# A change to a kernel

A Trainium2 kernel in raw Bass. Each change is traced through the code before it is run; then its result is given, and at the end why.

## The inputs

The reference program's inputs, by name, type and shape:

~~~text
x: float32 [8, 112, 512]
ctx_2048: float32 [8, 375, 512]
mask_Bx1xSxS2_ff0: float32 [8, 1, 112, 375]
L0_xattn_ln1_scale: float32 [512]
L0_xattn_ln1_offset: float32 [512]
L0_xattn_wq1: float32 [512, 2048]
L0_xattn_bq1: float32 [2048]
L0_xattn_wk1: float32 [512, 2048]
L0_xattn_bk1: float32 [2048]
L0_xattn_wv1: float32 [512, 2048]
L0_xattn_bv1: float32 [2048]
L0_xattn_wo1: float32 [2048, 512]
L0_xattn_bo1: float32 [512]
L0_xattn_bias_k1: float32 [1, 1, 16, 128]
L0_xattn_bias_v1: float32 [1, 1, 16, 128]
L0_xattn_ln2_scale: float32 [512]
L0_xattn_ln2_offset: float32 [512]
L0_xattn_wq2: float32 [512, 2048]
L0_xattn_bq2: float32 [2048]
L0_xattn_wk2: float32 [512, 2048]
L0_xattn_bk2: float32 [2048]
L0_xattn_wv2: float32 [512, 2048]
L0_xattn_bv2: float32 [2048]
L0_xattn_wo2: float32 [2048, 512]
L0_xattn_bo2: float32 [512]
L0_xattn_bias_k2: float32 [1, 1, 16, 128]
L0_xattn_bias_v2: float32 [1, 1, 16, 128]
L0_xattn_ln_mlp_scale: float32 [512]
L0_xattn_ln_mlp_offset: float32 [512]
L0_xattn_w_fc1: float32 [512, 2048]
L0_xattn_b_fc1: float32 [2048]
L0_xattn_w_fc2: float32 [2048, 512]
L0_xattn_b_fc2: float32 [512]
L1_xattn_Wq: float32 [512, 512]
L1_xattn_bq: float32 [512]
L1_xattn_Wk: float32 [512, 128]
L1_xattn_bk: float32 [128]
L1_xattn_Wv: float32 [512, 128]
L1_xattn_bv: float32 [128]
L1_xattn_Wo: float32 [512, 512]
L1_xattn_bo: float32 [512]
L1_xattn_gamma: float32 [512]
L1_xattn_beta: float32 [512]
~~~

## The kernel

This version passes the check below. Parts that the changes do not touch are left out, as marked.

~~~python
from contextlib import ExitStack
import numpy as np
import concourse.bass as bass
from concourse import mybir
from concourse.alu_op_type import AluOpType as ALU
F32 = mybir.dt.float32
F32R = mybir.dt.float32r
ACT = mybir.ActivationFunctionType
AX = mybir.AxisListType
P = 128
B, S, D = 8, 112, 512
T = 375
T1 = T + 1
C = D // P
LAYERS = 2
H, HD = 16, 128
G = 4
HG = H // G
TILES = [(0, 128), (128, 128), (256, T1 - 256)]
NT = len(TILES)
F = 2048
MG = F // D
FT = D // P
KV, HS = 8, 16
J = 4
# ... lines 26 to 28 left out
HB = B // 2
SETS = LAYERS * G
BODIES = SETS * B
MLP_BLOCK = SETS * 4
LAST_BLOCK = MLP_BLOCK + 2 * MG
# ... lines 34 to 36 left out
CREDIT = 8
# ... lines 38 to 40 left out
P_BK, P_BIASK, P_LAYER = 0, H, 2 * H
P_NORM = LAYERS * P_LAYER
P_FC1 = P_NORM + 3 * 2 * C
P_BK1 = P_FC1 + F // P
P_ALL = P_BK1 + 1
def build(nc, x_d, ctx_d, mask_d, w_d, wkv_d, par_d, pick_d, rows_d, wrow_d, gb_d, out_d, stop_after=None):
    st = ExitStack()
    with st:
# ... lines 49 to 52 left out
        def f32(ap):
            return ap.bitcast(F32)
# ... lines 55 to 57 left out
        hT = sb("hT", [P, C, B, S])
        w_split = sb("w_split", [P, 4, 2, 4 * D], F32R)
# ... lines 60 to 63 left out
        at = [sum(sizes[:i]) for i in range(6)]
        ctx_s = arena_r[:, at[0]:at[1]].rearrange("p (s l c t) -> p s l c t", s=2, l=2, c=C)
        hb_s = arena_r[:, at[1]:at[2]].rearrange("p (l c q) -> p l c q", l=2, c=C)
        qT_s = arena_r[:, at[2]:at[3]].rearrange("p (l h q) -> p l h q", l=2, h=HG)
        kT_s = arena_r[:, at[3]:at[4]].rearrange("p (s l t) -> p s l t", s=2, l=2)
        oT_s = arena_r[:, at[4]:at[5]].rearrange("p (l h q) -> p l h q", l=2, h=HG)
        half_ctx = at[1] // 2
        hm_s = arena_r[:, half_ctx:half_ctx + 2 * C * B * S].rearrange("p (l c n) -> p l c n", l=2, c=C)
        g_s = w_split[:, 2:4].rearrange("p k l n -> p (k l n)")[:, 0:2 * FT * B * S].rearrange(
            "p (l f n) -> p l f n", l=2, f=FT)
        kbias_s = sb("kbias_s", [P, 2, H], F32R)
        v_all = sb("v_all", [P, 2 * NT * D])
        v_sb = v_all[:, :].rearrange("p (s i n) -> p s i n", s=2, i=NT)
# ... lines 77 to 81 left out
        gelu = v_sb[:, 0, 0:2, 0:HB * S]
# ... lines 83 to 94 left out
        own = w_split[:, 2:4].rearrange("p k l n -> p (k l n)")
        sizes = [KV * T1, PAIRS * J * S, 2 * C * P, PICK]
        at = [sum(sizes[:i]) for i in range(5)]
        kh_all = own[:, at[0]:at[1]].rearrange("p (k t) -> p k t", k=KV)
        qh_all = own[:, at[1]:at[2]].rearrange("p (c j q) -> p c j q", c=PAIRS, j=J)
        wk1_s = own[:, at[2]:at[3]].rearrange("p (l c n) -> p l c n", l=2, c=C)
        pick = own[:, at[3]:at[4]]
        VW = NT * KV * 2 * HS
        v_wide = v_all[:, 0:2 * VW].rearrange("p (s i k n) -> p s i k n", s=2, i=NT, k=KV)
        PT = NT * J * S
        raw = w_raw[:, :, :].rearrange("p s n -> p (s n)")
        hT_flat = hT[:, :, :, :].rearrange("p c b q -> p (c b q)")
        free = [raw[:, 2 * C * P:2 * C * P + PT], raw[:, 2 * C * P + PT:2 * C * P + 2 * PT], hT_flat[:, 0:PT],
                hT_flat[:, PT:2 * PT], v_all[:, 2 * VW:2 * VW + PT]]
# ... lines 109 to 129 left out
        by_pe = {n: sem(n) for n in ("q_mm", "qt_mm", "k_mm", "s_mm", "t_mm", "pv_mm", "v_mm", "y_mm", "ht_mm",
                                     "fc1_mm", "fc2_mm", "vc_mm", "kc_mm", "s1_mm", "t1_mm", "pv1_mm",
                                     "pick_mm", "z_mm")}
        by_act = {n: sem(n) for n in ("w_hi", "ctx_hi", "hb_hi", "qt_hi", "k_hi", "exp_done", "pt_out", "o_hi", "root",
                                      "ht_even", "hm_hi", "gelu_done", "g_hi", "k1_hi", "exp1", "pt1_out", "qh_out", "z_out", "z_wide", "pick_out")}
        by_dve = {n: sem(n) for n in ("w_lo", "ctx_lo", "hb_lo", "q_out", "qt_lo", "k_lo", "max_done", "z_inv", "p_norm",
                                      "v_out", "o_lo", "y_add", "ln_step", "row_step", "hn_out", "ht_odd", "kbias", "hm_lo", "g_lo",
                                      "vc_out", "k1_lo", "rmax1", "nmax1", "z1_inv", "pt1_odd", "o_norm", "m_add", "fin")}
        by_pool = {n: sem(n) for n in ("k_col", "v_row", "bo_add", "pool_step", "wide_zero", "x_taken", "kh_out")}
        q_mm, qt_mm, k_mm, s_mm, t_mm, pv_mm, v_mm, y_mm, ht_mm, fc1_mm, fc2_mm, vc_mm, kc_mm, s1_mm, t1_mm, pv1_mm, pick_mm, z_mm = by_pe.values()
        (w_hi, ctx_hi, hb_hi, qt_hi, k_hi, exp_done, pt_out, o_hi, root, ht_even, hm_hi, gelu_done, g_hi, k1_hi, exp1,
         pt1_out, qh_out, z_out, z_wide, pick_out) = by_act.values()
        (w_lo, ctx_lo, hb_lo, q_out, qt_lo, k_lo, max_done, z_inv, p_norm, v_out, o_lo, y_add, ln_step, row_step, hn_out, ht_odd,
         kbias, hm_lo, g_lo, vc_out, k1_lo, rmax1, nmax1, z1_inv, pt1_odd, o_norm, m_add, fin) = by_dve.values()
        k_col, v_row, bo_add, pool_step, wide_zero, x_taken, kh_out = by_pool.values()
# ... lines 145 to 147 left out
        def settle(eng):
            eng.sem_inc(waited, 1)
        def w_of(kind, lo):
            return w_split[:, kind, lo, :].rearrange("p (c n) -> p c n", c=4)
        WV, WQ, WK, WO = range(4)
        W1, W2 = 0, 1
# ... lines 154 to 156 left out
        def _(sp):
# ... lines 158 to 167 left out
            with sp.Fori(0, LAYERS) as lay:
                sp.wait_ge(bo_add, lay * B + CREDIT)
                sp.dma_start(bo_bc[:, :], rows_d[lay, :].partition_broadcast(S)).then_inc(bo_loaded, 16)
                with sp.Fori(0, G) as g:
                    w = lay * G + g
# ... lines 173 to 184 left out
            if stop_after == "L0":
# ... lines 186 to 188 left out
                for s in range(2):
                    sp.wait_ge(ctx_loaded[s], 16 * (BODIES // 2 + 1))
                    sp.wait_ge(w_loaded[s], 16 * (MLP_BLOCK // 2 + 1))
                return
            sp.wait_ge(bo_add, LAYERS * B + CREDIT)
            sp.dma_start(bo_bc[:, :], rows_d[LAYERS, :].partition_broadcast(S)).then_inc(bo_loaded, 16)
            with sp.Fori(0, MG) as m:
                for j in range(2):
                    sp.wait_ge(w_lo, 4 * (MLP_BLOCK + 2 * m + j + 1) + CREDIT)
                    sp.dma_start(w_raw[:, j, :], w_d[MLP_BLOCK + 2 * m + j + 2]).then_inc(w_loaded[j], 16)
            sp.wait_ge(bo_add, (LAYERS + 1) * B + CREDIT)
            sp.dma_start(bo_bc[:, :], rows_d[LAYERS + 1, :].partition_broadcast(S)).then_inc(bo_loaded, 16)
# ... lines 201 to 205 left out
            sp.wait_ge(hm_lo, 2 * C + CREDIT)
            sp.dma_start(pick_raw, pick_d).then_inc(pick_loaded, 16)
            def keys_of(i):
                sp.wait_ge(k1_lo, i + 1 + CREDIT)
                for k in range(KV):
                    kv = ORDER[k]
                    sp.wait_ge(kh_out, KV * i + k - 1 + CREDIT)
                    for part in range(4):
                        first = kv % 2 * 4 * HS + part * HS
                        sp.dma_start(k_rows[k % 2][first:first + HS, :], f32(kh_s[kv * HS:(kv + 1) * HS, part % 2, 1:T1])
# ... lines 216 to 218 left out
            with sp.Fori(0, B // 2 - 1) as t:
                for bb in range(2):
                    i = 2 * t + bb
                    sp.wait_ge(vc_mm, i + 1 + CREDIT)
                    settle(sp)
# ... lines 224 to 235 left out
        def _(pool):
# ... lines 237 to 244 left out
            def add_bias_rows(times):
                pool.wait_ge(bo_loaded, (times + 1) * 16)
                for b in range(B):
                    pool.wait_ge(hn_out, times * B + b + 1 + CREDIT)
                    pool.tensor_tensor(x_sb[:, b, :], x_sb[:, b, :], bo_bc[:, :], ALU.add).then_inc(bo_add, 1)
            def body(n, bb, g):
                pool.wait_ge(v_out, NT * n + 1 + CREDIT)
                settle(pool)
                pool.tensor_copy(v_sb[0:1, bb, 0, :], wrow[0:1, 2, :]).then_inc(v_row, 1)
                for h in range(HG):
                    pool.wait_ge(s_mm, HG * n + h - 1 + CREDIT)
                    settle(pool)
                    pool.tensor_copy(kT_s[:, h % 2, :, 0:1], f32(kbias_s[:, :, bass.ds(g * HG + h, 1)])).then_inc(k_col, 1)
            with pool.Fori(0, LAYERS) as lay:
                add_bias_rows(lay)
                pool.wait_ge(kbias, 2 * lay + 2 + CREDIT)
                settle(pool)
                with pool.Fori(0, G) as g:
                    w = lay * G + g
                    pool.wait_ge(wrow_loaded, (w + 1) * 16)
                    settle(pool)
                    with pool.Fori(0, B // 2) as bp:
                        for bb in range(2):
                            body(w * B + bp * 2 + bb, bb, g)
# ... lines 269 to 278 stand in the diff
                pool.wait_ge(ht_mm, (LAYERS + 1) * B + b + CREDIT)
                settle(pool)
                pool.tensor_copy(xb_sb.unsqueeze(1), x_sb[:, bass.ds(b, 1), :]).then_inc(x_taken, 1)
# ... lines 282 to 289 stand in the diff
                pool.tensor_tensor(ctx_s[:, slot, 1, :, 1:T1], ctx_raw[:, slot], f32(ctx_s[:, slot, 0, :, 1:T1]),
                                   ALU.subtract).then_inc(ctx_lo, 1)
            def keys_out(i, ks, ctxs):
                for k in ks:
                    kv = ORDER[k]
                    rows = slice(kv % 2 * 4 * HS, (kv % 2 + 1) * 4 * HS)
                    if kv % 2:
                        pool.wait_ge(kh_out, KV * i + k + CREDIT)
                        pool.wait_ge(ctx_lo, BODIES + ctxs + CREDIT)
                    pool.wait_ge(rows_loaded[k % 2], 64 * (KV // 2 * i + k // 2 + 1) + CREDIT)
                    if i is not FIRST:
                        pool.wait_ge(s1_mm, J * (KV * (i - 1) + k + 1) + CREDIT)
                    settle(pool)
                    pool.tensor_copy(kh_all[rows, kv, 1:T1], k_rows[k % 2][rows, :]).then_inc(kh_out, 1)
                if KV - 1 in ks:
                    pool.wait_ge(kh_out, KV * (i + 1) + CREDIT)
            context_lo(1, 1)
            keys_out(FIRST, range(KV), 2)
            take_x(1)
            with pool.Fori(0, B // 2 - 1) as t:
                for bb in range(2):
                    i = 2 * t + bb
                    take_x(i + 2)
                    keys_out(i + 1, range(0, 4), i + 2)
                    context_lo(i + 2, bb)
                    keys_out(i + 1, range(4, KV), i + 3)
            keys_out(B - 1, range(KV), B)
        @block.scalar
        def _(act):
            credit(act, by_act)
            def split_block(kind, slot, loads, chunks=range(4)):
                act.wait_ge(w_loaded[slot], loads * 16)
                for c in chunks:
                    cols = slice(c * D, (c + 1) * D)
                    act.activation(w_split[:, kind, 0, cols], w_raw[:, slot, cols], ACT.Copy).then_inc(w_hi, 1)
            def split_context(n, slot, loads):
                act.wait_ge(ctx_loaded[slot], 16 * loads)
                act.wait_ge(k_mm, HG * (n - 1) + CREDIT)
                act.activation(ctx_s[:, slot, 0, :, 1:T1], ctx_raw[:, slot], ACT.Copy).then_inc(ctx_hi, 1)
            def split_h(n, b):
                act.wait_ge(q_mm, n + CREDIT)
                settle(act)
                act.activation(hb_s[:, 0], hT[:, :, b, :], ACT.Copy).then_inc(hb_hi, 1)
            def key_hi(n, h, lay, g):
                act.wait_ge(k_mm, HG * n + h + 1 + CREDIT)
                act.wait_ge(s_mm, HG * n + h - 1 + CREDIT)
                settle(act)
# ... lines 337 to 348 left out
                act.wait_ge(pv_mm, HG * (n + 1) + CREDIT)
                act.wait_ge(y_mm, n + CREDIT)
                act.activation(oT_s[:, 0], o_ps[:, 0:HG * S].rearrange("p (h q) -> p h q", h=HG),
                               ACT.Copy).then_inc(o_hi, 1)
            def queries_hi(n, bk, scale):
                act.wait_ge(qt_mm, n + 1 + CREDIT)
                act.activation(qT_s[:, 0], bk[:, 0:HG * S].rearrange("p (h q) -> p h q", h=HG), ACT.Copy,
                               scale=scale).then_inc(qt_hi, 1)
            def body(n, bb, b, lay, g, w, loads, last=False, last_group=False):
                split_context(n + 1, 1 - bb, loads)
                if last:
                    act.wait_ge(v_mm, NT * (n + 1) + CREDIT)
                    split_block(WV, 0, 2 * w + 3)
                key_hi(n, 0, lay, g)
                queries_hi(n, b_ps, SCALE0)
                key_hi(n, 1, lay, g)
                if not last_group:
                    split_h(n + 1, 0 if last else b + 1)
                exps(n, 0)
                key_hi(n, 2, lay, g)
# ... lines 369 to 387 stand in the diff
                        cols = a_ps[:, c * S:(c + 1) * S]
                        if par_at is None:
                            act.activation(hT[:, c, 2 * i, :], cols, ACT.Copy).then_inc(ht_even, 1)
                        else:
                            act.activation(hT[:, c, 2 * i, :], cols, ACT.Identity,
                                           scale=par[:, bass.ds(par_at + c, 1)],
# ... lines 394 to 400 stand in the diff
                    t = w * (B // 2) + bp
                    for bb in range(2):
                        body(2 * t + bb, bb, 2 * bp + bb, lay, g, w, t + 1 + bb)
                t = w * (B // 2) + B // 2 - 1
                for bb in range(2):
# ... lines 406 to 435 stand in the diff
                        k = half * FT + f
                        cols = slice(half * HB * S, (half + 1) * HB * S)
                        act.wait_ge(fc1_mm, 2 * FT * m + k + 1 + CREDIT)
                        act.wait_ge(g_lo, 2 * FT * m + k - 1 + CREDIT)
                        settle(act)
                        act.activation(gelu[:, k % 2, :], bank[k % 4][:, 0:HB * S], ACT.Gelu,
                                       bias=par[:, bass.ds(P_FC1 + m * FT + f, 1)]).then_inc(gelu_done, 1)
                        act.wait_ge(gelu_done, 2 * FT * m + k + 1 + CREDIT)
                        act.activation(g_s[:, 0, f, cols], gelu[:, k % 2, :], ACT.Copy).then_inc(g_hi, 1)
                split_block(W1, 0, MLP_BLOCK // 2 + m + 2)
                act.wait_ge(fc2_mm, B * (m + 1) + CREDIT)
                split_block(W2, 1, MLP_BLOCK // 2 + m + 2)
            act.wait_ge(wkv_loaded, 16)
            act.wait_ge(fc2_mm, MG * B + CREDIT)
            act.activation(wk1_s[:, 0].rearrange("p c n -> p (c n)"), wkv_raw[:, 0].rearrange("p c n -> p (c n)"),
                           ACT.Copy).then_inc(w_hi, 1)
            act.wait_ge(pick_loaded, 16)
            act.activation(pick, pick_raw, ACT.Copy).then_inc(pick_out, 1)
            def split_context1(i, slot, loads):
                act.wait_ge(ctx_loaded[slot], 16 * loads)
                act.wait_ge(kc_mm, i - 1 + CREDIT)
                act.activation(ctx_s[:, slot, 0, :, 1:T1], ctx_raw[:, slot], ACT.Copy).then_inc(ctx_hi, 1)
            def input_hi(i):
                act.wait_ge(ht_mm, (LAYERS + 1) * B + i + 1 + CREDIT)
# ... lines 460 to 481 left out
            def sums_wide(i, slot, last):
                act.wait_ge(z1_inv, i + 1 + CREDIT)
                act.wait_ge(qt_mm, BODIES + i + (1 if last else 2) + CREDIT)
# ... lines 485 to 505 left out
            def body1(i, slot, loads, last):
                if last:
                    for k in range(2, KV):
                        step(i, slot, k, following=k + 1 < KV)
                    sums_wide(i, slot, last)
# ... lines 511 to 520 left out
                step(i, slot, 7, late=lambda: sums_wide(i, slot, last), soon=lambda: picked_out(i + 1, 2))
# ... lines 522 to 539 left out
            norm(LAYERS + 1)
        @block.tensor
        def _(pe):
# ... lines 543 to 551 left out
            def values(n, i, slot, w, part=None):
                first, rows = TILES[i]
# ... lines 554 to 559 left out
                mm = product(out[0:rows, :], [
                    (lambda l, c=c: ctx_s[:, slot, l, c, first:first + rows], lambda l, c=c: w_of(WV, l)[:, c, :])
# ... lines 562 to 573 left out
            def keys(n, h, slot):
                pe.wait_ge(k_lo, HG * n + h - 1 + CREDIT)
                product(k_ps[h % 2][:, 0:T1], [
                    (lambda l, c=c: w_of(WK, l)[:, c, h * P:(h + 1) * P], lambda l, c=c: ctx_s[:, slot, l, c, :])
# ... lines 578 to 604 left out
            def body(n, bb, w, last=False, last_group=False):
                nxt = w + 1 if last else w
# ... lines 607 to 609 left out
                queries(n, WQ)
# ... lines 611 to 623 left out
                if not last_group:
# ... lines 625 to 628 left out
                if not last_group:
# ... lines 630 to 632 left out
                if not last_group:
                    values(n + 1, 2, 1 - bb, nxt, range(0, 1))
                head_out(n, 3, bb)
                if not last_group:
                    values(n + 1, 2, 1 - bb, nxt, range(1, C))
                pe.wait_ge(w_lo, 16 * w + 16 + CREDIT)
                if not last_group:
                    pe.wait_ge(v_out, NT * (n + 1) + 2 + CREDIT)
                project(n, WO)
            def turn_input(times):
                for b in range(B):
                    pe.wait_ge(hn_out, times * B + b + 1 + CREDIT)
                    if b % 2:
                        pe.wait_ge(ht_odd, C * (times * B // 2 + b // 2) + CREDIT)
                    else:
                        pe.wait_ge(ht_even, C * (times * B // 2 + b // 2) + CREDIT)
# ... lines 649 to 652 left out
            def group(w, last_group):
# ... lines 654 to 656 left out
                for bb in range(2):
                    body(w * B + B - 2 + bb, bb, w, bb == 1, bb == 1 and last_group)
            with pe.Fori(0, LAYERS) as lay:
                w = lay * G
                values(w * B, 0, 0, w)
                pe.wait_ge(y_add, w * B + CREDIT)
                values(w * B, 1, 0, w)
                values(w * B, 2, 0, w)
                pe.wait_ge(v_out, NT * (w * B + 1) + CREDIT)
                turn_input(lay)
                pe.wait_ge(ht_even, B * C // 2 * (lay + 1) + CREDIT)
                pe.wait_ge(ht_odd, B * C // 2 * (lay + 1) + CREDIT)
                settle(pe)
                with pe.Fori(0, G - 1) as g:
                    group(lay * G + g, False)
                group(lay * G + G - 1, True)
            if stop_after == "L0":
                return
            turn_input(LAYERS)
            with pe.Fori(0, MG) as m:
                pe.wait_ge(w_lo, 4 * (MLP_BLOCK + 2 * m + 1) + CREDIT)
                for half in range(2):
# ... lines 679 to 686 stand in the diff
                            for c in range(C)]).then_inc(fc1_mm, 1)
                pe.wait_ge(w_lo, 4 * (MLP_BLOCK + 2 * m + 2) + CREDIT)
                for b in range(B):
                    pe.wait_ge(g_lo, 2 * FT * m + (FT if b < HB else 2 * FT) + CREDIT)
                    pe.wait_ge(m_add, B * m + b - 1 + CREDIT)
                    product(bank[4 + b % 2][0:S, :], [
                        (lambda l, f=f: g_s[:, l, f, b * S:(b + 1) * S], lambda l, f=f: w_of(W2, l)[:, f, :])
                        for f in range(FT)]).then_inc(fc2_mm, 1)
            pe.wait_ge(ht_even, B * C // 2 * (LAYERS + 1) + CREDIT)
            pe.wait_ge(ht_odd, B * C // 2 * (LAYERS + 1) + CREDIT)
            def input_turn(i):
                pe.wait_ge(x_taken, i + 1 + CREDIT)
                pe.wait_ge(z_out, i - 1 + CREDIT)
                for c in range(C):
                    mm = pe.transpose(b_ps[:, c * S:(c + 1) * S], xb_sb[:, c * P:(c + 1) * P], ident[0:S, 0:S])
                mm.then_inc(ht_mm, 1)
            def keys1(i, slot):
                pe.wait_ge(y_add, BODIES + i - 1 + CREDIT)
                pe.wait_ge(ctx_lo, BODIES + i + 1 + CREDIT)
                product(c_ps[:, 0:T1], [(lambda l, c=c: wk1_s[:, l, c, :], lambda l, c=c: ctx_s[:, slot, l, c, :])
                                        for c in range(C)]).then_inc(kc_mm, 1)
# ... lines 708 to 720 left out
            def pick_pair(i, c):
# ... lines 722 to 727 left out
                for l in range(2):
                    first = c * P + 2 * HS * (1 - l)
                    mm = pe.matmul((b_ps, c_ps)[c % 2][:, 0:J * S], pick[:, first:first + P],
# ... lines 731 to 751 left out
            def heads1_out(i, slot, half):
                if half == 0:
                    pe.wait_ge(vc_out, i + 1 + CREDIT)
                    pe.wait_ge(o_norm, i + CREDIT)
                pe.wait_ge(pt1_out, 2 * (KV * i + PAIRS * (half + 1)) + CREDIT)
                pe.wait_ge(pt1_odd, KV * i + PAIRS * (half + 1) + CREDIT)
                for t in range(NT):
                    rows = P if t < NT - 1 else T - (NT - 1) * P
                    for c in range(PAIRS):
                        k = PAIRS * half + c
                        mm = pe.matmul(o_ps[2 * HS * c:2 * HS * (c + 1), 0:J * S], v_wide[0:rows, slot, t, ORDER[k], :],
                                       pT1[slot][k][0:rows, t, :], start=(half == 0 and t == 0), stop=(half == 1 and t == NT - 1))
# ... lines 764 to 769 left out
            def body1(i, slot, loads, last):
                probs1_turn(i, 2)
                scores1(i, 4, range(0, 2))
                if not last:
                    input_turn(i + 1)
                scores1(i, 4, range(2, 3))
                if not last:
# ... lines 777 to 780 left out
                if not last:
# ... lines 782 to 785 left out
                if not last:
# ... lines 787 to 792 left out
                if not last:
                    pick_pair(i + 1, 0)
                scores1(i, 7, range(2, 4))
                if not last:
                    values1(i + 1, 1 - slot, loads)
                probs1_turn(i, 6)
                if not last:
                    scores1(i + 1, 0, range(0, 2))
                    scores1(i + 1, 0, range(2, 3))
                    pick_pair(i + 1, 1)
                    scores1(i + 1, 0, range(3, 4))
                probs1_turn(i, 7)
                if not last:
                    scores1(i + 1, 1, range(0, 2))
                    pick_pair(i + 1, 2)
                    scores1(i + 1, 1, range(2, 3))
                    pick_pair(i + 1, 3)
                    scores1(i + 1, 1, range(3, 4))
                    probs1_turn(i + 1, 0)
                    scores1(i + 1, 2, range(0, 2))
                    pe.wait_ge(qh_out, PAIRS * (i + 1) + 3 + CREDIT)
                sums_turn(i)
                heads1_out(i, slot, 1)
                if not last:
                    scores1(i + 1, 2, range(2, 4))
                    probs1_turn(i + 1, 1)
                    scores1(i + 1, 3, range(0, 2))
                    pe.wait_ge(qh_out, PAIRS * (i + 2) + CREDIT)
# ... lines 821 to 827 stand in the diff
            queries1(0)
            pe.wait_ge(wkv_loaded, 16)
            values1(0, 0, BODIES // 2 + 1)
            queries_turn(BODIES, b_ps)
            pe.wait_ge(pick_out, 1 + CREDIT)
            for c in range(PAIRS):
# ... lines 834 to 840 stand in the diff
            with pe.Fori(0, B // 2 - 1) as t:
                for bb in range(2):
                    body1(2 * t + bb, bb, BODIES // 2 + t + 1 + bb, False)
            for bb in range(2):
                body1(B - 2 + bb, bb, BODIES // 2 + B // 2, bb == 1)
        @block.vector
        def _(dve):
            credit(dve, by_dve)
            def low(out_hi, out_lo, full, s_hi, count, s_lo):
                dve.wait_ge(s_hi, count + CREDIT)
                dve.tensor_tensor(out_lo, full, f32(out_hi), ALU.subtract).then_inc(s_lo, 1)
            def split_block(kind, slot, blocks, chunks=range(4)):
                for c in chunks:
                    cols = slice(c * D, (c + 1) * D)
                    low(w_split[:, kind, 0, cols], w_split[:, kind, 1, cols], w_raw[:, slot, cols], w_hi, 4 * blocks + c + 1, w_lo)
            def split_context(n, slot):
                low(ctx_s[:, slot, 0, :, 1:T1], ctx_s[:, slot, 1, :, 1:T1], ctx_raw[:, slot], ctx_hi, n + 1, ctx_lo)
            def split_h(n, b):
                low(hb_s[:, 0], hb_s[:, 1], hT[:, :, b, :], hb_hi, n + 1, hb_lo)
            def add_out(n, b, bk=b_ps):
                dve.wait_ge(y_mm, n + 1 + CREDIT)
                dve.tensor_tensor(x_sb[:, b, :], x_sb[:, b, :], bk[0:S, :], ALU.add).then_inc(y_add, 1)
            def queries_out(n, bk=a_ps):
                dve.wait_ge(q_mm, n + 1 + CREDIT)
                dve.tensor_tensor(q_sb[:, :], bk[0:S, :], wrow[0:S, 0, :], ALU.add).then_inc(q_out, 1)
# ... lines 866 to 874 left out
                dve.tensor_tensor(v_sb[0:rows, slot, i, :], (a_ps, b_ps, a_ps)[i][0:rows, :], wrow[0:rows, 1, :],
                                  ALU.add).then_inc(v_out, 1)
            def key_lo(n, h, lay, g):
                dve.wait_ge(k_hi, HG * n + h + 1 + CREDIT)
                dve.scalar_tensor_tensor(kT_s[:, h % 2, 1, 1:T1], k_ps[h % 2][:, 1:T1],
                                         par[:, bass.ds(lay * P_LAYER + P_BK + g * HG + h, 1)],
                                         f32(kT_s[:, h % 2, 0, 1:T1]), ALU.add, ALU.subtract).then_inc(k_lo, 1)
            def row_max(n, h):
                dve.wait_ge(s_mm, HG * n + h + 1 + CREDIT)
                dve.tensor_reduce(nmax[:, 0, h:h + 1], s_ps[h % 2][0:S, 0:T1], AX.X, ALU.max, negate=True).then_inc(max_done, 1)
            def normalise(n, h):
                dve.wait_ge(exp_done, HG * n + h + 1 + CREDIT)
                dve.reciprocal(rz[:, 0, h:h + 1], zsum[:, 0, h:h + 1]).then_inc(z_inv, 1)
                dve.wait_ge(z_inv, HG * n + h + 1 + CREDIT)
                dve.tensor_scalar(p_sb[:, h % 2, 0:T1], p_sb[:, h % 2, 0:T1], rz[:, 0, h:h + 1], None,
                                  ALU.mult).then_inc(p_norm, 1)
            def heads_lo(n):
                dve.wait_ge(o_hi, n + 1 + CREDIT)
                dve.tensor_tensor(oT_s[:, 1], o_ps[:, 0:HG * S].rearrange("p (h q) -> p h q", h=HG), f32(oT_s[:, 0]),
                                  ALU.subtract).then_inc(o_lo, 1)
# ... lines 895 to 919 stand in the diff
                    value_out(n + 1, 0, 1 - bb)
                row_max(n, 3)
# ... lines 922 to 928 stand in the diff
                dve.wait_ge(y_add, n + 1 + CREDIT)
                settle(dve)
                row_stats(b)
            def norm(times, eps, calls):
                base = LN_STEPS * times
                dve.wait_ge(row_step, calls + CREDIT)
                settle(dve)
                for b in range(B):
                    dve.bn_aggr(mv[:, b, :], stats[:, b, :]).then_inc(ln_step, 1)
                dve.wait_ge(ln_step, base + B + CREDIT)
                dve.tensor_scalar(rstd[:, 0, :], mv[:, :, 1], eps, None, ALU.add).then_inc(ln_step, 1)
                dve.wait_ge(root, times + 1 + CREDIT)
                dve.reciprocal(rstd[:, 2, :], rstd[:, 1, :]).then_inc(ln_step, 1)
                r, a, v = rstd[:, 2, :], rstd[:, 1, :], rstd[:, 0, :]
                dve.wait_ge(ln_step, base + B + 2 + CREDIT)
                dve.tensor_tensor(a, r, r, ALU.mult).then_inc(ln_step, 1)
                dve.wait_ge(ln_step, base + B + 3 + CREDIT)
                dve.tensor_tensor(a, a, v, ALU.mult).then_inc(ln_step, 1)
                dve.wait_ge(ln_step, base + B + 4 + CREDIT)
                dve.tensor_scalar(a, a, -0.5, 1.5, ALU.mult, ALU.add).then_inc(ln_step, 1)
# ... lines 949 to 951 left out
            def normed(times, b):
                dve.wait_ge(ht_mm, times * B + b - 1 + CREDIT)
                dve.tensor_scalar(hn[:, b % 2, :], x_sb[:, b, :], mv[:, b, 0:1], rstd[:, 2, b:b + 1],
                                  ALU.subtract, ALU.mult).then_inc(hn_out, 1)
            def input_odd(times, b, par_at):
                dve.wait_ge(ht_mm, times * B + b + 1 + CREDIT)
                for c in range(C):
                    cols = b_ps[:, c * S:(c + 1) * S]
                    if par_at is None:
                        dve.tensor_copy(hT[:, c, b, :], cols).then_inc(ht_odd, 1)
                    else:
                        dve.tensor_scalar(hT[:, c, b, :], cols, par[:, bass.ds(par_at + c, 1)],
                                          par[:, bass.ds(par_at + C + c, 1)], ALU.mult, ALU.add).then_inc(ht_odd, 1)
            def input_norm(times, par_at, between=None):
                norm(times, EPS0, B + times * BODIES // 2)
                for b in range(B):
                    if between:
                        between(b)
                    normed(times, b)
                    if b % 2 == 0 and b:
                        input_odd(times, b - 1, par_at)
# ... lines 973 to 979 stand in the diff
                with dve.Fori(0, B // 2 - 1) as bp:
                    for bb in range(2):
                        body(w * B + 2 * bp + bb, bb, 2 * bp + bb, lay, g, w)
                for bb in range(2):
                    body(w * B + B - 2 + bb, bb, B - 2 + bb, lay, g, w, bb == 1, bb == 1 and last_group)
            split_context(0, 0)
            split_block(WV, 0, 0)
# ... lines 987 to 992 stand in the diff
                def values_between(b):
                    if b == 0:
# ... lines 995 to 1021 stand in the diff
                    for f in range(FT):
                        k = half * FT + f
                        cols = slice(half * HB * S, (half + 1) * HB * S)
                        low(g_s[:, 0, f, cols], g_s[:, 1, f, cols], gelu[:, k % 2, :], g_hi, 2 * FT * m + k + 1, g_lo)
                for b in range(B):
                    if b == 2:
                        split_block(W1, 0, MLP_BLOCK + 2 * m + 2)
                    dve.wait_ge(fc2_mm, B * m + b + 1 + CREDIT)
                    dve.tensor_tensor(x_sb[:, b, :], x_sb[:, b, :], bank[4 + b % 2][0:S, :], ALU.add).then_inc(m_add, 1)
                split_block(W2, 1, MLP_BLOCK + 2 * m + 3)
            low(wk1_s[:, 0].rearrange("p c n -> p (c n)"), wk1_s[:, 1].rearrange("p c n -> p (c n)"),
                wkv_raw[:, 0].rearrange("p c n -> p (c n)"), w_hi, 4 * (LAST_BLOCK + 2) + 1, w_lo)
            def values1_out(i, slot):
                dve.wait_ge(vc_mm, i + 1 + CREDIT)
                dve.wait_ge(pv1_mm, 2 * i - 2 + CREDIT)
                for t in range(NT):
                    rows = P if t < NT - 1 else T - (NT - 1) * P
                    for a in range(2):
                        dst = v_wide[0:rows, slot, t, a::2, a * HS:(a + 1) * HS]
                        src = c_ps[0:rows, t * P:(t + 1) * P].rearrange("p (c n) -> p c n", c=PAIRS)
                        bias = wrow[0:rows, 1, 0:P].rearrange("p (c n) -> p c n", c=PAIRS)
# ... lines 1043 to 1050 left out
            def masked(i, slot, k, js=range(J)):
                dve.wait_ge(t1_mm, NT * (KV * i + k - 1) + CREDIT)
                for j in js:
                    dve.wait_ge(s1_mm, J * (KV * i + k) + j + 1 + CREDIT)
                    settle(dve)
# ... lines 1056 to 1085 left out
            def body1(i, slot, loads, last):
                if last:
# ... lines 1088 to 1093 left out
                    dve.wait_ge(bo_add, B * (LAYERS + 1) + i + 1 + CREDIT)
                    add_out(BODIES + i, i, c_ps)
                    dve.wait_ge(y_add, BODIES + i + 1 + CREDIT)
                    settle(dve)
                    row_stats(i)
                    return
                step(i, slot, 2, soon=lambda: input_lo(i + 1))
                step(i, slot, 3, late=lambda: keys1_lo(i + 1), soon=lambda: queries_out(BODIES + i + 1, b_ps))
                step(i, slot, 4, soon=lambda: queries_lo(BODIES + i + 1, b_ps, SCALE1))
                step(i, slot, 5, soon=lambda: values1_out(i + 1, 1 - slot))
                dve.wait_ge(mask_loaded[1 - slot], 16 * B // 2 if loads is None else 16 * (loads - 1 + slot))
                step(i, slot, 6)
                sums_inverse(i, slot)
                step(i, slot, 7)
                step(i + 1, 1 - slot, 0, late=lambda: heads1_norm(i), soon=lambda: heads1_lo(i))
                dve.wait_ge(bo_add, B * (LAYERS + 1) + i + 1 + CREDIT)
                step(i + 1, 1 - slot, 1, late=lambda: add_out(BODIES + i, i, c_ps))
                dve.wait_ge(y_add, BODIES + i + 1 + CREDIT)
                settle(dve)
                row_stats(i)
            input_lo(0)
# ... lines 1115 to 1121 stand in the diff
            masked(0, 0, 0)
            masked(0, 0, 1)
            step(0, 0, 0)
            step(0, 0, 1)
            with dve.Fori(0, B // 2 - 1) as t:
                for bb in range(2):
                    body1(2 * t + bb, bb, t + 2, False)
            for bb in range(2):
                body1(B - 2 + bb, bb, None, bb == 1)
            dve.wait_ge(y_add, BODIES + B + CREDIT)
            norm(LAYERS + 1, EPS1, B + BODIES + B)
            dve.wait_ge(gb_loaded, 16)
            for b in range(B):
                dve.tensor_scalar(x_sb[:, b, :], x_sb[:, b, :], mv[:, b, 0:1], rstd[:, 2, b:b + 1],
                                  ALU.subtract, ALU.mult).then_inc(m_add, 1)
                dve.wait_ge(m_add, B * MG + 2 * b + 1 + CREDIT)
                dve.tensor_tensor(x_sb[:, b, :], x_sb[:, b, :], gb[:, 0, :], ALU.mult).then_inc(m_add, 1)
                dve.wait_ge(m_add, B * MG + 2 * b + 2 + CREDIT)
                dve.tensor_tensor(x_sb[:, b, :], x_sb[:, b, :], gb[:, 1, :], ALU.add).then_inc(fin, 1)
def lay_out(a):
    f = {k: np.asarray(v) for k, v in a.items()}
# ... lines 1143 to 1146 left out
    for i in range(LAYERS):
        for g in range(G):
            cols = slice(g * D, (g + 1) * D)
            blocks += [w_in(L(n, i)[:, cols]) for n in ("wv", "wq", "wk")] + [w_in(L("wo", i)[cols, :])]
    for m in range(MG):
        cols = slice(m * D, (m + 1) * D)
        blocks += [w_in(f["L0_xattn_w_fc1"][:, cols]), w_in(f["L0_xattn_w_fc2"][cols, :])]
# ... lines 1154 to 1158 left out
    for i in range(LAYERS):
# ... lines 1160 to 1170 left out
    wrow = [np.stack([L(n, i).reshape(-1)[g * D:(g + 1) * D] for n in ("bq", "bv", "bias_v")])
            for i in range(LAYERS) for g in range(G)]
    last = np.zeros((3, D), np.float32)
    last[0] = by_j(f["L1_xattn_bq"])
    last[1, 0:KV * HS] = f["L1_xattn_bv"]
    ctx = f["ctx_2048"].reshape(B, T, C, P).transpose(0, 3, 2, 1)
    return {
# ... lines 1178 to 1180 left out
        "wrow": np.stack(wrow + [last]), "gb": np.stack([f["L1_xattn_gamma"], f["L1_xattn_beta"]]),
# ... lines 1182 to 1192 left out
~~~

## The check

Each version is built for the chip and then run in the instruction-level simulator with its race detector on. The run must end, and the outputs must be finite and agree with the reference within bounds. A version can fail by a data race, a semaphore race, a deadlock, NaN or inf, wrong values, a read of memory that it has not written, or a refusal by the build. The simulator fills memory that was never written with NaN and refuses most reads of bytes that still belong to an earlier tile.

## Change 1, to the kernel above

~~~diff
--- before.py
+++ after.py
@@ -269,10 +269,6 @@
             if stop_after == "L0":
                 return
             add_bias_rows(LAYERS)
-            pool.wait_ge(fc2_mm, MG * B + CREDIT)
-            pool.wait_ge(g_lo, MG * FT * 2 + CREDIT)
-            pool.memset(f32(own[:, 0:at[1]]), 0.0).then_inc(wide_zero, 1)
-            pool.memset(v_all[:, 0:2 * VW], 0.0).then_inc(wide_zero, 1)
             for s in range(2 * J):
                 pool.memset(p_sb[:, s, T:NT * P], 0.0).then_inc(wide_zero, 1)
             def take_x(b):
@@ -282,8 +278,12 @@
                 pool.tensor_tensor(x_sb[:, bass.ds(b, 1), :], x_sb[:, bass.ds(b, 1), :], bo_bc[:, :].unsqueeze(1),
                                    ALU.add).then_inc(bo_add, 1)
             pool.wait_ge(bo_loaded, (LAYERS + 2) * 16)
+            pool.wait_ge(m_add, (MG - 1) * B + 1 + CREDIT)
+            take_x(0)
+            pool.wait_ge(fc2_mm, MG * B + CREDIT)
+            pool.memset(f32(own[:, 0:at[1]]), 0.0).then_inc(wide_zero, 1)
+            pool.memset(v_all[:, 0:2 * VW], 0.0).then_inc(wide_zero, 1)
             pool.wait_ge(m_add, MG * B + CREDIT)
-            take_x(0)
             def context_lo(i, slot):
                 pool.wait_ge(ctx_hi, BODIES + i + 1 + CREDIT)
                 settle(pool)
@@ -369,19 +369,21 @@
                 exps(n, 1)
                 probs_out(n, 0)
                 key_hi(n, 3, lay, g)
-                if last and not last_group:
+                if last:
                     split_block(WQ, 1, 2 * w + 3)
                 probs_out(n, 1)
                 exps(n, 2)
                 probs_out(n, 2)
                 exps(n, 3)
                 probs_out(n, 3)
+                if last and not last_group:
+                    split_block(WK, 0, 2 * w + 4)
                 heads_hi(n)
             def norm(times):
                 act.wait_ge(ln_step, LN_STEPS * times + B + 1 + CREDIT)
                 act.activation(rstd[:, 1, :], rstd[:, 0, :], ACT.Sqrt).then_inc(root, 1)
-            def input_out(times, par_at):
-                for i in range(B // 2):
+            def input_out(times, par_at, turns=range(B // 2)):
+                for i in turns:
                     act.wait_ge(ht_mm, times * B + 2 * i + 1 + CREDIT)
                     settle(act)
                     for c in range(C):
@@ -394,7 +396,6 @@
                                            bias=par[:, bass.ds(par_at + C + c, 1)]).then_inc(ht_even, 1)
             def group(lay, g, last_group):
                 w = lay * G + g
-                split_block(WK, 0, 2 * w + 2)
                 act.wait_ge(y_mm, B * w + CREDIT)
                 split_block(WO, 1, 2 * w + 2)
                 with act.Fori(0, B // 2 - 1) as bp:
@@ -406,30 +407,33 @@
                     body(2 * t + bb, bb, B - 2 + bb, lay, g, w, t + 1 + bb, bb == 1, bb == 1 and last_group)
             split_context(0, 0, 1)
             split_block(WV, 0, 1)
+            split_block(WQ, 1, 1)
             act.wait_ge(par_loaded, 16)
             with act.Fori(0, LAYERS) as lay:
                 norm(lay)
-                input_out(lay, P_NORM + lay * 2 * C)
+                input_out(lay, P_NORM + lay * 2 * C, range(0, 1))
+                act.wait_ge(ht_even, C * (B // 2 * lay + 1) + CREDIT)
+                split_h(lay * BODIES // 2, 0)
+                input_out(lay, P_NORM + lay * 2 * C, range(1, B // 2))
                 act.wait_ge(ht_even, B * C // 2 * (lay + 1) + CREDIT)
                 act.wait_ge(ht_odd, B * C // 2 * (lay + 1) + CREDIT)
-                split_h(lay * BODIES // 2, 0)
-                split_block(WQ, 1, 2 * G * lay + 1)
+                split_block(WK, 0, 2 * G * lay + 2)
                 with act.Fori(0, G - 1) as g:
                     group(lay, g, False)
                 group(lay, G - 1, True)
             if stop_after == "L0":
                 return
             norm(LAYERS)
-            input_out(LAYERS, P_NORM + LAYERS * 2 * C)
-            act.wait_ge(ht_even, B * C // 2 * (LAYERS + 1) + CREDIT)
-            act.wait_ge(ht_odd, B * C // 2 * (LAYERS + 1) + CREDIT)
             act.wait_ge(y_mm, BODIES + CREDIT)
-            for c in range(C):
-                for half in range(2):
-                    cols = slice(half * HB * S, (half + 1) * HB * S)
+            for half in range(2):
+                turns = range(half * HB // 2, (half + 1) * HB // 2)
+                input_out(LAYERS, P_NORM + LAYERS * 2 * C, turns)
+                act.wait_ge(ht_even, C * (LAYERS * B // 2 + turns[-1] + 1) + CREDIT)
+                act.wait_ge(ht_odd, C * (LAYERS * B // 2 + turns[-1] + 1) + CREDIT)
+                cols = slice(half * HB * S, (half + 1) * HB * S)
+                for c in range(C):
                     act.activation(hm_s[:, 0, c, cols], hT[:, c, half * HB:(half + 1) * HB, :].rearrange("p b q -> p (b q)"),
                                    ACT.Copy).then_inc(hm_hi, 1)
-            split_block(W2, 1, MLP_BLOCK // 2 + 1)
             with act.Fori(0, MG) as m:
                 for half in range(2):
                     for f in range(FT):
@@ -679,8 +683,8 @@
                     for f in range(FT):
                         k = half * FT + f
                         cols = slice(half * HB * S, (half + 1) * HB * S)
-                        if k < FT * 2:
-                            pe.wait_ge(hm_lo, 2 * C + CREDIT)
+                        if f == 0:
+                            pe.wait_ge(hm_lo, C * (half + 1) + CREDIT)
                         pe.wait_ge(gelu_done, 2 * FT * m + k - 3 + CREDIT)
                         product(bank[k % 4][:, 0:HB * S], [
                             (lambda l, c=c: w_of(W1, l)[:, c, f * P:(f + 1) * P], lambda l, c=c: hm_s[:, l, c, cols])
@@ -821,7 +825,6 @@
                 project(BODIES + i, LO, c_ps)
                 if not last:
                     scores1(i + 1, 3, range(2, 4))
-            pe.wait_ge(m_add, B * MG + CREDIT)
             input_turn(0)
             pe.wait_ge(w_lo, 4 * (LAST_BLOCK + 2) + 1 + CREDIT)
             keys1(0, 0)
@@ -834,7 +837,7 @@
                 pick_pair(0, c)
             scores1(0, 0, range(J))
             scores1(0, 1, range(J))
-            pe.wait_ge(wide_zero, 2 + 2 * J + CREDIT)
+            pe.wait_ge(m_add, B * MG + CREDIT)
             for k in range(2):
                 probs1_turn(0, k)
                 scores1(0, k + 2, range(J))
@@ -895,25 +898,29 @@
             def row_stats(b):
                 dve.bn_stats(stats[:, b, :], x_sb[:, b, :]).then_inc(row_step, 1)
             def body(n, bb, b, lay, g, w, last=False, last_group=False):
+                queries_out(n)
                 split_context(n + 1, 1 - bb)
-                queries_out(n)
-                if last:
-                    split_block(WV, 0, 4 * w + 4)
                 key_lo(n, 0, lay, g)
                 queries_lo(n, b_ps, SCALE0)
+                if last:
+                    split_block(WV, 0, 4 * w + 4, range(0, 2))
                 key_lo(n, 1, lay, g)
                 row_max(n, 0)
                 if not last_group:
                     split_h(n + 1, 0 if last else b + 1)
+                if last:
+                    split_block(WV, 0, 4 * w + 4, range(2, 4))
                 normalise(n, 0)
                 key_lo(n, 2, lay, g)
                 row_max(n, 1)
                 normalise(n, 1)
                 key_lo(n, 3, lay, g)
                 row_max(n, 2)
-                if last and not last_group:
-                    split_block(WQ, 1, 4 * w + 5)
+                if last:
+                    split_block(WQ, 1, 4 * w + 5, range(0, 2))
                 normalise(n, 2)
+                if last:
+                    split_block(WQ, 1, 4 * w + 5, range(2, 4))
                 if not last_group:
                     if last:
                         dve.wait_ge(wrow_loaded, 16 * (w + 2))
@@ -922,7 +929,11 @@
                 normalise(n, 3)
                 if not last_group:
                     value_out(n + 1, 1, 1 - bb)
+                if last and not last_group:
+                    split_block(WK, 0, 4 * w + 6, range(0, 2))
                 heads_lo(n)
+                if last and not last_group:
+                    split_block(WK, 0, 4 * w + 6, range(2, 4))
                 if not last_group:
                     value_out(n + 1, 2, 1 - bb)
                 add_out(n, b)
@@ -973,7 +984,6 @@
                 input_odd(times, B - 1, par_at)
             def group(lay, g, last_group):
                 w = lay * G + g
-                split_block(WK, 0, 4 * w + 2)
                 split_block(WO, 1, 4 * w + 3)
                 dve.wait_ge(bo_add, B * (lay + 1) + CREDIT)
                 settle(dve)
@@ -987,6 +997,7 @@
             dve.wait_ge(x_loaded, 16)
             for b in range(B):
                 row_stats(b)
+            split_block(WQ, 1, 1)
             dve.wait_ge(par_loaded, 16)
             with dve.Fori(0, LAYERS) as lay:
                 first = lay * (BODIES // 2)
@@ -995,27 +1006,29 @@
                         dve.wait_ge(wrow_loaded, 16 * (lay * G + 1))
                     if b < NT:
                         value_out(first, b, 0)
+                    if b == B - 2:
+                        split_h(first, 0)
                 dve.wait_ge(y_add, first + CREDIT)
                 input_norm(lay, P_NORM + lay * 2 * C, values_between)
                 dve.wait_ge(k_col, lay * (BODIES // 2) * HG + CREDIT)
                 bias_k = par[:, bass.ds(lay * P_LAYER + P_BIASK, H)]
                 dve.tensor_copy(kbias_s[:, 0, :], bias_k).then_inc(kbias, 1)
                 low(kbias_s[:, 0, :], kbias_s[:, 1, :], bias_k, kbias, 2 * lay + 1, kbias)
-                split_h(first, 0)
-                split_block(WQ, 1, 4 * G * lay + 1)
+                split_block(WK, 0, 4 * G * lay + 2)
+                settle(dve)
                 with dve.Fori(0, G - 1) as g:
                     group(lay, g, False)
                 group(lay, G - 1, True)
             if stop_after == "L0":
                 return
             dve.wait_ge(y_add, BODIES + CREDIT)
-            input_norm(LAYERS, P_NORM + LAYERS * 2 * C)
-            for c in range(C):
-                for half in range(2):
-                    cols = slice(half * HB * S, (half + 1) * HB * S)
+            def input_parts(half):
+                cols = slice(half * HB * S, (half + 1) * HB * S)
+                for c in range(C):
                     low(hm_s[:, 0, c, cols], hm_s[:, 1, c, cols],
-                        hT[:, c, half * HB:(half + 1) * HB, :].rearrange("p b q -> p (b q)"), hm_hi, 2 * c + half + 1, hm_lo)
-            split_block(W2, 1, MLP_BLOCK + 1)
+                        hT[:, c, half * HB:(half + 1) * HB, :].rearrange("p b q -> p (b q)"), hm_hi, C * half + c + 1, hm_lo)
+            input_norm(LAYERS, P_NORM + LAYERS * 2 * C, lambda b: input_parts(0) if b == B - 1 else None)
+            input_parts(1)
             dve.wait_ge(bo_add, B * (LAYERS + 1) + CREDIT)
             with dve.Fori(0, MG) as m:
                 for half in range(2):
@@ -1115,7 +1128,7 @@
             keys1_lo(0)
             dve.wait_ge(wrow_loaded, 16 * (SETS + 1))
             queries_out(BODIES, b_ps)
-            dve.wait_ge(wide_zero, 2 + CREDIT)
+            dve.wait_ge(wide_zero, 2 * J + 2 + CREDIT)
             values1_out(0, 0)
             queries_lo(BODIES, b_ps, SCALE1)
             dve.wait_ge(mask_loaded[0], 16)
~~~

### Trace

1. Hunks in order.
 - Pool: the `own` and `v_all` memsets move behind `take_x(0)`; the `g_lo` wait goes; the `p_sb` tail memsets now come first in `wide_zero`; `take_x(0)` waits for `m_add` at `(MG - 1) * B + 1`.
 - ACT body: WQ is split in every last body; the next WK is split in the last body unless `last_group`.
 - ACT head: WQ block 1 is split once; `split_h` moves after turn 0; `hm_s` is made half by half; the first W2 split goes.
 - PE: fc1 waits for `hm_lo` per half; the `m_add` wait moves behind `input_turn(0)` and replaces the `wide_zero` wait.
 - DVE: `queries_out` comes first; weight splits are cut into chunk pairs; WK moves to the body and layer head; `hm_s` low parts go by half; `wide_zero` is waited to `2 * J + 2`.

2. Are weight blocks still split in order? Set w uses 4w (WV), 4w+1 (WQ), 4w+2 (WK) and 4w+3 (WO). The last body of w now gives 4w+4, 4w+5 and 4w+6 on both engines, and the next group gives 4w+7.
 - w=0: WV 4, WQ 5, WK 6; ACT loads for WQ are 2w+3=3 and for WK 2w+4=4. Slot 0 holds blocks 0,2,4,6, so block 6 is its fourth load. It agrees.
 - w=3 (last of layer 0): 16, 17, then WK at the layer head with DVE block `4 * G * lay + 2`=18 and load `2 * G * lay + 2`=10=18/2+1.
 - w=7: WV is block 32=W1, WQ is block 33=W2; W1=0 and W2=1 are the same kinds. Load 2·7+3=17 equals the removed `MLP_BLOCK // 2 + 1`. The next split is `MLP_BLOCK + 2 * m + 2`=34.
 The chunk pairs keep c=0..3 in order, so every `w_hi` and `w_lo` count fits.

3. Can a weight be overwritten while PE reads it? ACT splits WQ after `key_hi(n, 3)`, which waited `k_mm` at HG·n+4. `queries(n, WQ)` stands near the head of PE's body. The Trainium skill states that matmuls start and complete in program order, so a key product issued later covers it; the placement of keys 3 is in left-out lines. WK is written after the same wait, which covers all four key products. DVE writes low parts only after `w_hi`. Closed as far as printed.

4. Can the earlier splits deadlock? ACT's WK needs block 4w+6, whose slot is free after WV 4w+4 is split on DVE; DVE finishes WV before `normalise(n, 0)`, without WK. SP's load loop is left out, and its position cannot be checked. On DVE, `split_h` and WV chunks 2,3 stand after `row_max(n, 0)`, needing `s_mm` of head 0. Whether PE asks for the full WV before that score is in left-out lines; the printed value calls stand late in the body. No cycle appears in print.

5. Does `queries_out(n)` before `split_context(n + 1)` wait on anything new? It needs `q_mm` n+1, whose queries use `hb_s` and WQ, already made; context n+1 is for the next body. Closed.

6. Early `split_h` at a layer head: ACT waits `ht_even` at `C * (B // 2 * lay + 1)`, lay=1: 4·5=20, its own turn 0. DVE comes at b=6 and waits `hb_hi`, which orders `hT[:, :, 0]` and `hb_s[:, 0]`. ACT does not need DVE's later trips to reach turn 0. Closed.

7. `hm_s` by half: `HB // 2`=2, so turns are 0,1 and 2,3. Half 0 waits `ht_even` and `ht_odd` at C·(8+2)=40. DVE, at b=7 in `input_parts(0)`, has done `input_odd` for 1, 3 and 5, so `ht_odd` has reached 32+12=44. ACT therefore proceeds; `hm_hi` counts are 1..4, then 5..8, matching `C * half + c + 1`. Then `normed` 7 and `input_odd` 7 let ACT pass half 1. PE's turn 6 needs `ht_even` of turn 2, which ACT reaches after half 0. No cycle.
 `hm_s` starts at half of the context (slot 1) and runs over hb, qT, kT and oT. `act.wait_ge(y_mm, BODIES + CREDIT)` precedes the first write, and the last project closes those PE reads.

8. PE now enters fc1 half 0 at `hm_lo` 4. DVE raises that before `input_odd(7)` reads `b_ps`, and ACT may still read turn 3 from `a_ps`. fc1 k=0..3 wait for no gelu and write `bank[0..3]`. Could these be the same banks? If `a_ps` or `b_ps` were in `bank[0:4]`, this would be a PSUM race. The bank table is left out, so the printed lines show no overlap.

9. `input_turn(0)` writes `b_ps` after `x_taken` 1, without the old `m_add` wait. fc2 for b=7 waits only for `m_add` through b=5, so DVE may still read `bank[4]` and `bank[5]`. The danger needs `b_ps` to be one of those two; again the table decides. `keys1(0, 0)` on `c_ps` is safe either way: its `w_lo` count comes from DVE's `low(wk1_s...)`, issued after all `m_add` adds. Banks 6 and 7 suit `a_ps` and `b_ps` in both steps; this is not printed.

10. Pool `take_x(0)`: m=3, b=0 gives `m_add` 25=(4−1)·8+1, so `x_sb[:, 0]` is final. It needs `bo_loaded` 64; SP issues that after `bo_add` 24, which `add_bias_rows(LAYERS)` supplies, and after its MLP weight loads. The last such wait, 4·(MLP_BLOCK+8), is met at the end of m=2. DVE's `bo_add` wait of 24 is unaffected by a 25th. No deadlock.

11. Memsets. `own` and `v_all` wait for all 32 fc2 products; PE waited there for `g_lo` 8·3+8=32, equal to the removed `MG * FT * 2`. This covers gelu reads and `g_s` writes. `wk1_s` begins at `at[2]`, outside the memset of `0:at[1]`.
 The `p_sb` tails start at column 375, the last column of layer probabilities. They come after `add_bias_rows(LAYERS)`, whose `hn_out` follows DVE's `y_add` BODIES, so PE's turns and products have ended. Any alias of `p_sb` is in left-out lines.

12. Removed PE wait on `wide_zero`: total is 8+2=10, and DVE waits 10 before `values1_out(0, 0)`, then `masked` and `step`. PE's probabilities derive from those, and `v_wide` is guarded by `vc_out`. Pool writes `kh_all` after its own memset in the same partitions. The inner waits of `probs1_turn` are left out, but the data chain runs through DVE. The DVE wait cannot block pool: its memsets need only `fc2_mm` and `take_x(0)`.

13. New DVE `settle` after the WK split only raises `waited`. New operands keep their old engines and memories. Nothing there.

14. Weighing: counts, loads and half-by-half order all close. The riskiest accesses are fc1's first four banks against `a_ps`/`b_ps`, and `input_turn(0)` on `b_ps` against banks 4 and 5; both depend on an unseen table, and no printed line shows an overlap. The riskiest access that does close is the `own` memset, by `pool.wait_ge(fc2_mm, MG * B + CREDIT)`. The forecast is a pass, with a PSUM data race as the chief alternative.

Verdict before the run: it passes the check (chance of passing: 66 in 100).

### Result

The version failed with a data race.

~~~text
RaceCondition: Single-core race (core 0)
WRITE(w_split) without proper synchronization with prior op WRITE(w_split) which is Pool instruction #368, but this WRITE is only synchronized with Pool instructions through #366.
Prior Instruction I-730 :  PL Memset wait:S[fc2_mm]>=40 out=[dt.float32@w_split_set+8192:[[16384, 128], [1, 3008]]] mode=Const constant=0  update:S[wide_zero]++1
Current Instruction I-738 :  PL TensorCopy out=[dt.float32r@w_split_set+8193:[[16384, 64], [1, 375]]] in=[dt.float32@w_raw_set+3712:[[4096, 64], [1, 375]]]  update:S[kh_out]++1
~~~

## Trying a fix

The message pairs Pool's memset I-730 (#368, `own[:, 0:at[1]]`, 3008 columns) with Pool's key copy I-738 into `kh_all[rows, kv, 1:T1]`, starting inside those bytes. Pool's issue order is no completion wait. Formerly both wide memsets preceded `take_x(0)`, so `x_taken`, `ht_mm`, `kc_mm`, `k1_lo` and likely `rows_loaded` carried their completion back to Pool. The change put `take_x(0)` first; that chain now reaches only #366, likely the `x_taken` copy, two instructions before #368. Step 12 took same-engine order for enough. The repair must make Pool wait for the memset before its first key copy. `wide_zero` receives 2 * J + 2 increments altogether; waiting for all before `keys_out(FIRST, range(KV), 2)` covers every later copy and keeps the early `take_x(0)`. The `v_all` reader on DVE already waits for that total.

~~~diff
--- before.py
+++ after.py
@@ -305,4 +305,5 @@
                     pool.wait_ge(kh_out, KV * (i + 1) + CREDIT)
             context_lo(1, 1)
+            pool.wait_ge(wide_zero, 2 * J + 2 + CREDIT)
             keys_out(FIRST, range(KV), 2)
             take_x(1)
~~~

The total of `wide_zero` is 8 tail memsets plus 2, so the wait counts every increment and holds the key copies behind #368. `settle(pool)` already follows the waits in `keys_out`. It cannot block, because those memsets were issued earlier and need only `fc2_mm` and the finished `take_x(0)`. The remaining risk is a second fault the first hid, chiefly the removed PE wait on `wide_zero` or `b_ps` against banks 4 and 5. A pass is more likely. Chance of passing: 77 in 100.

The patched version passed the check.

The run confirms that the wait on `wide_zero` cures the reported pair; the patched version was not run on a chip. The total 2 * J + 2 also holds the key copies behind the `v_all` memset, one memset more than the pair needs. The early `take_x(0)` stays.

The first try's "The `v_all` reader on DVE" is wrong: `values1_out` writes `v_wide` there. The body of `keys1_lo` and the increments of `rows_loaded` are in left-out lines, so the links from `kc_mm` to `k1_lo` and from `k1_lo` to `rows_loaded` are inferred, though the try marks only `rows_loaded` as likely. That #366 is the `x_taken` copy is inferred from the printed order of Pool's instructions.

## Why change 1 failed

The deciding rule comes from the message: Pool order alone does not order two Pool writes to the same bytes; a wait that covers the first, or an explicit drain, must. Before the change, PE's wait for `x_taken` in `input_turn(0)`, ahead of `keys1(0, 0)`, carried the memsets' completion. DVE's `wide_zero` wait stands after `keys1_lo(0)`, so `k1_lo` does not carry it now.

On a chip (not run) the reported pair looks harmless. Both operands start at partition 0, so the same Q7 core serves each partition, and the Trainium skill has a core start the next instruction after its share of the last. Copies with odd `kv` start at partition 64, on other cores. They first wait for `kh_out` of the preceding copy, whose completion takes all eight cores.

The trace in hindsight. Step 12 went wrong: "Pool writes `kh_all` after its own memset in the same partitions." It closed on Pool program order without asking which wait proves the memset complete. The GPSIMD page of the Trainium skill says that consecutive Pool instructions are no barrier between cores, and the odd `kv` copies do start at partition 64.

Step 14 then called the `own` memset closed by the `fc2_mm` wait, which covers the earlier accesses by PE and, through PE's `g_lo` waits, by ACT and DVE, but not Pool's later writes. The numbers in steps 2, 7, 10 and 11 recount correctly.

The PSUM doubts of steps 8 and 9 were left open rather than claimed. The patched version has those lines unchanged and passed.

To carry over. When a Pool memset is moved past an instruction whose semaphore was carrying its completion, retrace the waits of each later Pool access to those bytes. If none reaches the memset, program order does not satisfy this checker.
